# A change to a kernel

A Trainium2 kernel in Tile for eight cores. Each change is traced through the code before it is run; then its result is given, and at the end why.

## The inputs

From the reference program:

~~~python
kernel_name = 'mk_xattn_seq_d1_seqx_r2_9a43aa'
~~~

The reference program's inputs, by name, type and shape, before any split over the cores:

~~~text
x: bfloat16 [8, 512, 1024]
ctx_2048: bfloat16 [8, 512, 1024]
mask_Bx1xSxS2_ff0: bfloat16 [8, 1, 512, 512]
L0_xattn_Wq: bfloat16 [1024, 1024]
L0_xattn_bq: bfloat16 [1024]
L0_xattn_Wk: bfloat16 [1024, 256]
L0_xattn_bk: bfloat16 [256]
L0_xattn_Wv: bfloat16 [1024, 256]
L0_xattn_bv: bfloat16 [256]
L0_xattn_Wo: bfloat16 [1024, 1024]
L0_xattn_bo: bfloat16 [1024]
L0_xattn_gamma: bfloat16 [1024]
L0_xattn_beta: bfloat16 [1024]
~~~

## The kernel

This version passes the check below.

~~~python
import concourse.bass as bass
import concourse.tile as tile
from concourse import mybir
from concourse.libnrt import (
    PhysicalAddress,
    get_dma_mask_from_physical,
    logical_to_physical_core_id,
)
from concourse.masks import make_identity
from contextlib import ExitStack
F32 = mybir.dt.float32
BF16 = mybir.dt.bfloat16
ACT = mybir.ActivationFunctionType
ALU = mybir.AluOpType
AX = mybir.AxisListType
ENG = mybir.EngineType
CORES = ("core_a", "core_b", "hbm")
def input_shard_spec():
    return {
        "x": (CORES, None, None),
        "ctx_2048": (CORES, None, None),
        "mask_Bx1xSxS2_ff0": (CORES, None, None, None),
    }
def kernel(tc, ins, outs):
    nc = tc.nc
    out = outs[0]
    x = ins["x"]
    ctx = ins["ctx_2048"]
    mask = ins["mask_Bx1xSxS2_ff0"]
    Wq, bq = ins["L0_xattn_Wq"], ins["L0_xattn_bq"]
    Wk, bk = ins["L0_xattn_Wk"], ins["L0_xattn_bk"]
    Wv, bv = ins["L0_xattn_Wv"], ins["L0_xattn_bv"]
    Wo, bo = ins["L0_xattn_Wo"], ins["L0_xattn_bo"]
    gamma, beta = ins["L0_xattn_gamma"], ins["L0_xattn_beta"]
    SCALE = 1.0 / (32.0 ** 0.5)
    EPS = 1e-6
    es = ExitStack()
    with es:
        P1 = es.enter_context(tc.sbuf_pool(name="persist", bufs=1))
        WK = es.enter_context(tc.sbuf_pool(name="work", bufs=2))
        PT = es.enter_context(tc.sbuf_pool(name="ptp", bufs=10))
        PS_S = es.enter_context(tc.psum_pool(name="ps_s", bufs=5))
        PS_M = es.enter_context(tc.psum_pool(name="ps_m", bufs=3))
        xT = P1.tile([128, 8, 512], BF16, name="xT")
        cT = P1.tile([128, 8, 512], BF16, name="cT")
        wq = P1.tile([128, 8, 1024], BF16, name="wq")
        wk = P1.tile([128, 8, 256], BF16, name="wk")
        wv = P1.tile([128, 8, 256], BF16, name="wv")
        wo = P1.tile([128, 8, 1024], BF16, name="wo")
        qT = P1.tile([128, 8, 512], BF16, name="qT")
        kT = P1.tile([128, 2, 512], BF16, name="kT")
        v1 = P1.tile([128, 4, 8, 33], BF16, name="v1")
        em = P1.tile([128, 4, 512], BF16, name="em")
        xr = P1.tile([128, 4, 1024], BF16, name="xr")
        brow = P1.tile([10, 128], BF16, name="brow")
        bqk = P1.tile([128, 10], F32, name="bqk")
        bqt, bkt = bqk[:, 0:8], bqk[:, 8:10]
        bvb = P1.tile([128, 256], BF16, name="bvb")
        bob = P1.tile([128, 1024], BF16, name="bob")
        gab = P1.tile([128, 1024], BF16, name="gab")
        beb = P1.tile([128, 1024], BF16, name="beb")
        ident = P1.tile([128, 128], BF16, name="ident")
        recip = P1.tile([128, 4, 32], F32, name="recip")
        nhalf = P1.tile([128, 1], F32, name="nhalf")
        rmax = P1.tile([128, 4], F32, name="rmax")
        nmax = P1.tile([128, 4], F32, name="nmax")
        arena = P1.tile([128, 28, 1024], BF16, name="arena")
        wqr = arena[:, 0:8, :]
        mk = arena[:, 8:10, :].rearrange("p a n -> p (a n)").rearrange("p (c s) -> p c s", c=4)
        emn = arena[:, 10:12, :].rearrange("p a n -> p (a n)").rearrange("p (c s) -> p c s", c=4)
        make_identity(nc, ident[:])
        nc.vector.memset(nhalf[:], -0.5)
        nc.vector.memset(v1[:, :, :, 32:33], 1.0)
        def wview(W, c0, c1, b0=0, b1=8):
            return W[b0 * 128:b1 * 128, c0:c1].rearrange("(b p) n -> p b n", p=128)
        for a in range(2):
            nc.gpsimd.dma_start(
                out=brow[a * 4:a * 4 + 4, :].rearrange("j (g d) -> j g d", g=4),
                in_=bq[a * 512:(a + 1) * 512].rearrange("(g j d) -> j g d", g=4, j=4))
        nc.gpsimd.dma_start(out=brow[8:10, :], in_=bk.rearrange("(a r) -> a r", a=2))
        nc.sync.dma_start_transpose(out=cT[:, :, 0:256], in_=ctx[0, 0:256])
        nc.scalar.dma_start(out=wk[:, :, 0:128], in_=wview(Wk, 0, 128))
        nc.scalar.dma_start(out=wqr[:, 0:4, 0:512], in_=wview(Wq, 0, 512, 0, 4))
        nc.scalar.dma_start(out=wqr[:, 4:8, 0:512], in_=wview(Wq, 0, 512, 4, 8))
        nc.sync.dma_start_transpose(out=xT[:, :, 0:256], in_=x[0, 0:256])
        nc.scalar.dma_start(out=mk, in_=mask[0, 0].rearrange("(c p) s -> p c s", p=128))
        nc.sync.dma_start_transpose(out=cT[:, :, 256:512], in_=ctx[0, 256:512])
        nc.scalar.dma_start(out=wv[:], in_=wview(Wv, 0, 256))
        nc.scalar.dma_start(out=bvb[:], in_=bv[:].partition_broadcast(128))
        nc.scalar.dma_start(out=wk[:, :, 128:256], in_=wview(Wk, 128, 256))
        nc.sync.dma_start(out=wqr[:, :, 512:1024], in_=wview(Wq, 512, 1024))
        nc.sync.dma_start_transpose(out=xT[:, :, 256:512], in_=x[0, 256:512])
        nc.sync.dma_start(out=xr[:], in_=x[0].rearrange("(c p) n -> p c n", p=128))
        nc.sync.dma_start(out=bob[:], in_=bo[:].partition_broadcast(128))
        nc.sync.dma_start(out=wo[:], in_=wview(Wo, 0, 1024))
        nc.sync.dma_start(out=gab[:], in_=gamma[:].partition_broadcast(128))
        nc.sync.dma_start(out=beb[:], in_=beta[:].partition_broadcast(128))
        def misc(dt=F32, n=512):
            return PS_M.tile([128, n], dt, name="misc", tag="misc")
        def bias_prep():
            pb = misc(BF16, 1024)
            nc.tensor.transpose(pb[:, 0:10], brow[:], ident[0:10, 0:10])
            nc.vector.tensor_copy(out=bqk[:], in_=pb[:, 0:10])
        def mask_exp():
            nc.vector.tensor_reduce(out=rmax[:], in_=mk, op=ALU.max, axis=AX.X)
            nc.vector.tensor_scalar(out=nmax[:], in0=rmax[:], scalar1=-1.0, scalar2=None, op0=ALU.mult)
            for lc in range(4):
                nc.scalar.activation(emn[:, lc, :], mk[:, lc, :], ACT.Exp, bias=nmax[:, lc:lc + 1], scale=1.0)
        def mask_t(hf):
            pt = misc(BF16, 1024)
            for c2 in range(2):
                for lc in range(4):
                    c = hf * 2 + c2
                    nc.tensor.transpose(pt[:, (c2 * 4 + lc) * 128:(c2 * 4 + lc + 1) * 128],
                                        emn[:, lc, c * 128:(c + 1) * 128], ident[:])
            nc.vector.tensor_copy(out=em[:, hf * 2:hf * 2 + 2, :].rearrange("p c l -> p (c l)"), in_=pt[:])
        def perm_q(a, b2, eng):
            B = slice(b2 * 4, b2 * 4 + 4)
            src = wqr[:, B, a * 512:(a + 1) * 512].rearrange("p b (g j d) -> p b g j d", g=4, j=4)
            dst = wq[:, B, a * 512:(a + 1) * 512].rearrange("p b (j g d) -> p b g j d", g=4, j=4)
            for j in range(4):
                eng.tensor_copy(out=dst[:, :, :, j, :], in_=src[:, :, :, j, :])
        def evict_bias(dst, src, b, eng):
            if eng == "act":
                nc.scalar.activation(dst, src, ACT.Identity, bias=b, scale=1.0)
            else:
                nc.vector.tensor_scalar(out=dst, in0=src, scalar1=b, scalar2=None, op0=ALU.add)
        def proj_k(a, h, eng="dve"):
            H = slice(h * 256, h * 256 + 256)
            ps = misc()
            for b in range(8):
                nc.tensor.matmul(ps[:, 0:256], wk[:, b, a * 128:(a + 1) * 128], cT[:, b, H], start=b == 0, stop=b == 7)
            evict_bias(kT[:, a, H], ps[:, 0:256], bkt[:, a:a + 1], eng)
        def proj_q(a, j, h, eng="dve"):
            H = slice(h * 256, h * 256 + 256)
            ps = misc()
            for b in range(8):
                nc.tensor.matmul(ps[:, 0:256], wq[:, b, a * 512 + j * 128:a * 512 + (j + 1) * 128], xT[:, b, H],
                                 start=b == 0, stop=b == 7)
            evict_bias(qT[:, a * 4 + j, H], ps[:, 0:256], bqt[:, a * 4 + j:a * 4 + j + 1], eng)
        def proj_v(c):
            ps = misc()
            for b in range(8):
                nc.tensor.matmul(ps[:, 0:256], cT[:, b, c * 128:(c + 1) * 128], wv[:, b, :], start=b == 0, stop=b == 7)
            nc.vector.tensor_tensor(out=v1[:, c, :, 0:32], in0=ps[:, 0:256].rearrange("p (g d) -> p g d", d=32),
                                    in1=bvb[:].rearrange("p (g d) -> p g d", d=32), op=ALU.add)
        pts = {}
        def burst(lc, a, c):
            L = slice(lc * 128, (lc + 1) * 128)
            pt = PT.tile([128, 4, 512], BF16, name="pt", tag="pt")
            pts[lc, a, c] = pt
            sps = []
            for g in range(4):
                sp = PS_S.tile([128, 512], F32, name="sp", tag="sp")
                r = slice(32 * g, 32 * g + 32)
                nc.tensor.matmul(sp[:], kT[r, a, c * 128:(c + 1) * 128],
                                 qT[r, a * 4:a * 4 + 4, L], start=True, stop=True)
                sps.append(sp)
            for g in range(4):
                nc.scalar.activation(pt[:, g, :], sps[g][:], ACT.Exp, scale=SCALE)
            v = pt[:].rearrange("p g (j l) -> p (g j) l", j=4)
            e = em[:, c, L].unsqueeze(1).to_broadcast([128, 16, 128])
            eng = nc.gpsimd if c == 0 else nc.vector
            eng.tensor_tensor(out=v, in0=v, in1=e, op=ALU.mult)
        os_ = {}
        def pv(lc, a, gp):
            if a == 0 and gp == 0:
                os_[lc] = WK.tile([128, 1024], BF16, name="o", tag="o")
            o = os_[lc]
            ps = misc()
            for hh in range(8):
                g, j = gp * 2 + hh // 4, hh % 4
                for c in range(4):
                    nc.tensor.matmul(ps[:, hh * 33:hh * 33 + 33],
                                     pts[lc, a, c][:, g, j * 128:(j + 1) * 128], v1[:, c, a * 4 + g, :],
                                     start=c == 0, stop=c == 3)
            h0 = a * 16 + gp * 8
            pvv = ps[:, 0:264].rearrange("p (h e) -> p h e", e=33)
            nc.vector.reciprocal(recip[:, lc, h0:h0 + 8], pvv[:, :, 32])
            nc.vector.tensor_tensor(out=o[:, h0 * 32:(h0 + 8) * 32].rearrange("p (h d) -> p h d", d=32),
                                    in0=pvv[:, :, 0:32],
                                    in1=recip[:, lc, h0:h0 + 8].unsqueeze(2).to_broadcast([128, 8, 32]),
                                    op=ALU.mult)
        oTs, ys, sts = {}, {}, {}
        def otr(lc, a):
            if a == 0:
                oTs[lc] = WK.tile([128, 8, 128], BF16, name="oT", tag="oT")
            tp = misc(BF16, 1024)
            for b in range(4):
                nc.tensor.transpose(tp[:, b * 128:(b + 1) * 128],
                                    os_[lc][:, a * 512 + b * 128:a * 512 + (b + 1) * 128], ident[:])
            nc.vector.tensor_copy(out=oTs[lc][:, a * 4:a * 4 + 4, :].rearrange("p b l -> p (b l)"), in_=tp[:, 0:512])
        ops = {}
        def oproj(lc, n, b0, b1):
            N = slice(n * 512, (n + 1) * 512)
            if b0 == 0:
                ops[lc, n] = misc()
            ps = ops[lc, n]
            for b in range(b0, b1):
                nc.tensor.matmul(ps[:], oTs[lc][:, b, :], wo[:, b, N], start=b == 0, stop=b == 7)
            if b1 < 8:
                return
            if n == 0:
                ys[lc] = WK.tile([128, 1024], BF16, name="y", tag="y")
                sts[lc] = WK.tile([128, 2, 6], F32, name="st", tag="st")
            y, st = ys[lc], sts[lc]
            nc.vector.tensor_tensor(out=y[:, N], in0=ps[:], in1=xr[:, lc, N], op=ALU.add)
            nc.vector.bn_stats(out=st[:, n, :], in_=y[:, N])
            if n == 1:
                finish(lc)
        rank0 = {}
        def finish(lc):
            y, st = ys[lc], sts[lc]
            mv = WK.tile([128, 2], F32, name="mv", tag="mv")
            nc.vector.bn_aggr(out=mv[:], in_=st[:].rearrange("p a b -> p (a b)"))
            ve = WK.tile([128, 1], F32, name="ve", tag="ve")
            nc.vector.tensor_scalar(out=ve[:], in0=mv[:, 1:2], scalar1=EPS, scalar2=None, op0=ALU.add)
            rs = WK.tile([128, 1], F32, name="rs", tag="rs")
            nc.gpsimd.tensor_tensor(out=rs[:], in0=ve[:], in1=nhalf[:], op=ALU.pow)
            yo = WK.tile([128, 1024], BF16, name="yo", tag="yo")
            nc.vector.tensor_scalar(out=yo[:], in0=y[:], scalar1=mv[:, 0:1], scalar2=rs[:],
                                    op0=ALU.subtract, op1=ALU.mult)
            nc.vector.tensor_tensor(out=yo[:], in0=yo[:], in1=gab[:], op=ALU.mult)
            nc.vector.tensor_tensor(out=yo[:], in0=yo[:], in1=beb[:], op=ALU.add)
            send(lc, yo)
        coll = {}
        def send(lc, yo):
            cc = coll["cc"]
            sem = cc.sems[lc]
            R = slice(lc * 128, (lc + 1) * 128)
            for arm in tc.SwitchCoreId([ENG.Pool, ENG.SP], n=256):
                rank = arm.logical % 8
                root = logical_to_physical_core_id(arm.logical - rank, arm.node_id_4, trn_type="TRN2")
                if rank != 0:
                    pa = PhysicalAddress.from_phys(root, node_id=arm.node_id_4)
                    slot = (rank - 1) * 4 + lc
                    cc.remote_dma(
                        arena[:, slot, :], yo[:], remote_sem=sem, pid=pa.pnc, routing_id=pa.rid,
                        dma_engine_mask=get_dma_mask_from_physical(arm.pa.phys, root))
                else:
                    inc = 0
                    for r in range(1, 8):
                        src = logical_to_physical_core_id(arm.logical + r, arm.node_id_4, trn_type="TRN2")
                        inc += bin(get_dma_mask_from_physical(src, root)).count("1")
                    av = arena[:].rearrange("p (r c) n -> p r c n", c=4)[:, :, lc, :]
                    if lc == 0:
                        cc.wait_entry_barrier(synchronizes=[arena[:]])
                    nc.sync.dma_start(out=out[0, R, :], in_=yo[:])
                    cc.wait_inc(sem, inc, acquire=[av])
                    nc.sync.dma_start(out=out[1:8, R, :].rearrange("r p f -> p r f"), in_=av)
        units = [(0, 0), (1, 0), (0, 1), (1, 1), (2, 0), (2, 1), (3, 0), (3, 1)]
        bursts = [(lc, a, c) for lc, a in units for c in range(4)]
        work = []
        def add(cost, after, f, *args):
            work.append((cost, after, f, args))
        for c in range(4):
            add(1.1, 0, proj_v, c)
        add(1.1, 0, proj_k, 1, 0)
        add(1.1, 0, proj_k, 1, 1)
        for j in range(4):
            add(1.1, 0, proj_q, 1, j, 0)
        for gp in range(2):
            add(0.85, 5, pv, 0, 0, gp)
        for gp in range(2):
            add(0.85, 9, pv, 1, 0, gp)
        for j in range(4):
            add(1.1, 0, proj_q, 0, j, 1)
        for gp in range(2):
            add(0.85, 13, pv, 0, 1, gp)
        add(0.3, 14, otr, 0, 0)
        for j in range(2):
            add(1.1, 0, proj_q, 1, j, 1)
        add(0.3, 14, otr, 0, 1)
        for n in range(2):
            add(2.1, 15, oproj, 0, n, 0, 8)
        for j in range(2, 4):
            add(1.1, 0, proj_q, 1, j, 1)
        for gp in range(2):
            add(0.85, 17, pv, 1, 1, gp)
        add(0.3, 18, otr, 1, 0)
        for gp in range(2):
            add(0.85, 21, pv, 2, 0, gp)
        add(0.3, 18, otr, 1, 1)
        for n in range(2):
            add(2.1, 19, oproj, 1, n, 0, 8)
        for gp in range(2):
            add(0.85, 25, pv, 2, 1, gp)
        add(0.3, 25, otr, 2, 0)
        add(0.3, 26, otr, 2, 1)
        for n in range(2):
            add(2.1, 26, oproj, 2, n, 0, 8)
        for gp in range(2):
            add(0.85, 29, pv, 3, 0, gp)
        add(0.3, 30, otr, 3, 0)
        for n in range(2):
            add(1.05, 30, oproj, 3, n, 0, 4)
        for gp in range(2):
            add(0.85, 32, pv, 3, 1, gp)
        add(0.3, 32, otr, 3, 1)
        for n in range(2):
            add(1.05, 32, oproj, 3, n, 4, 8)
        with tc.manual_schedule(engines={ENG.PE}):
            for b2 in range(2):
                perm_q(0, b2, nc.vector)
            bias_prep()
            proj_k(0, 0)
            mask_exp()
            for j in range(4):
                proj_q(0, j, 0, "act" if j % 2 else "dve")
            proj_k(0, 1)
            mask_t(0)
            mask_t(1)
            burst(*bursts[0])
            for b2 in range(2):
                perm_q(1, b2, nc.vector)
            for lc in range(4):
                nc.gpsimd.tensor_tensor(out=xr[:, lc, :], in0=xr[:, lc, :], in1=bob[:], op=ALU.add)
            coll["cc"] = es.enter_context(
                tc.collective(replica_groups=[list(range(8))], shared_outs=[arena[:]], sems=4))
            total = sum(w[0] for w in work)
            done, wi = 0.0, 0
            for k in range(1, 33):
                target = total * k / 32.0
                while wi < len(work) and (k == 32 or (done < target and work[wi][1] <= k - 1)):
                    cost, after, f, args = work[wi]
                    f(*args)
                    done += cost
                    wi += 1
                if k < 32:
                    burst(*bursts[k])
~~~

## The check

Each version is built for the chip and then run in the instruction-level simulator with its race detector on. The run must end, and the outputs must be finite and agree with the reference within bounds. A version can fail by a data race, a semaphore race, a deadlock, NaN or inf, wrong values, a read of memory that it has not written, or a refusal by the build. The simulator fills memory that was never written with NaN and refuses most reads of bytes that still belong to an earlier tile. Tile gives a tile its slot at its first write; tiles of one tag take their slots in the order in which the code first writes them, while other ready work may be reordered; a deadlock over slots is found when the kernel is built.

## Change 1, to the kernel above

~~~diff
--- before.py
+++ after.py
@@ -79,15 +79,15 @@
                 in_=bq[a * 512:(a + 1) * 512].rearrange("(g j d) -> j g d", g=4, j=4))
         nc.gpsimd.dma_start(out=brow[8:10, :], in_=bk.rearrange("(a r) -> a r", a=2))
         nc.sync.dma_start_transpose(out=cT[:, :, 0:256], in_=ctx[0, 0:256])
-        nc.scalar.dma_start(out=wk[:, :, 0:128], in_=wview(Wk, 0, 128))
-        nc.scalar.dma_start(out=wqr[:, 0:4, 0:512], in_=wview(Wq, 0, 512, 0, 4))
-        nc.scalar.dma_start(out=wqr[:, 4:8, 0:512], in_=wview(Wq, 0, 512, 4, 8))
-        nc.sync.dma_start_transpose(out=xT[:, :, 0:256], in_=x[0, 0:256])
-        nc.scalar.dma_start(out=mk, in_=mask[0, 0].rearrange("(c p) s -> p c s", p=128))
+        nc.scalar.dma_start(out=wk[:], in_=wview(Wk, 0, 256))
         nc.sync.dma_start_transpose(out=cT[:, :, 256:512], in_=ctx[0, 256:512])
         nc.scalar.dma_start(out=wv[:], in_=wview(Wv, 0, 256))
         nc.scalar.dma_start(out=bvb[:], in_=bv[:].partition_broadcast(128))
-        nc.scalar.dma_start(out=wk[:, :, 128:256], in_=wview(Wk, 128, 256))
+        nc.scalar.dma_start(out=wqr[:, 0:4, 0:512], in_=wview(Wq, 0, 512, 0, 4))
+        nc.scalar.dma_start(out=wqr[:, 4:8, 0:512], in_=wview(Wq, 0, 512, 4, 8))
+        nc.sync.dma_start_transpose(out=xT[:, :, 0:128], in_=x[0, 0:128])
+        nc.sync.dma_start(out=mk, in_=mask[0, 0].rearrange("(c p) s -> p c s", p=128))
+        nc.sync.dma_start_transpose(out=xT[:, :, 128:256], in_=x[0, 128:256])
         nc.sync.dma_start(out=wqr[:, :, 512:1024], in_=wview(Wq, 512, 1024))
         nc.sync.dma_start_transpose(out=xT[:, :, 256:512], in_=x[0, 256:512])
         nc.sync.dma_start(out=xr[:], in_=x[0].rearrange("(c p) n -> p c n", p=128))
@@ -101,9 +101,10 @@
             pb = misc(BF16, 1024)
             nc.tensor.transpose(pb[:, 0:10], brow[:], ident[0:10, 0:10])
             nc.vector.tensor_copy(out=bqk[:], in_=pb[:, 0:10])
-        def mask_exp():
+        def mask_max():
             nc.vector.tensor_reduce(out=rmax[:], in_=mk, op=ALU.max, axis=AX.X)
             nc.vector.tensor_scalar(out=nmax[:], in0=rmax[:], scalar1=-1.0, scalar2=None, op0=ALU.mult)
+        def mask_exp():
             for lc in range(4):
                 nc.scalar.activation(emn[:, lc, :], mk[:, lc, :], ACT.Exp, bias=nmax[:, lc:lc + 1], scale=1.0)
         def mask_t(hf):
@@ -114,12 +115,16 @@
                     nc.tensor.transpose(pt[:, (c2 * 4 + lc) * 128:(c2 * 4 + lc + 1) * 128],
                                         emn[:, lc, c * 128:(c + 1) * 128], ident[:])
             nc.vector.tensor_copy(out=em[:, hf * 2:hf * 2 + 2, :].rearrange("p c l -> p (c l)"), in_=pt[:])
-        def perm_q(a, b2, eng):
+        def perm_q(a, b2, engs):
             B = slice(b2 * 4, b2 * 4 + 4)
             src = wqr[:, B, a * 512:(a + 1) * 512].rearrange("p b (g j d) -> p b g j d", g=4, j=4)
             dst = wq[:, B, a * 512:(a + 1) * 512].rearrange("p b (j g d) -> p b g j d", g=4, j=4)
             for j in range(4):
-                eng.tensor_copy(out=dst[:, :, :, j, :], in_=src[:, :, :, j, :])
+                if engs[j] == "act":
+                    nc.scalar.copy(dst[:, :, :, j, :], src[:, :, :, j, :])
+                else:
+                    eng = nc.vector if engs[j] == "dve" else nc.gpsimd
+                    eng.tensor_copy(out=dst[:, :, :, j, :], in_=src[:, :, :, j, :])
         def evict_bias(dst, src, b, eng):
             if eng == "act":
                 nc.scalar.activation(dst, src, ACT.Identity, bias=b, scale=1.0)
@@ -131,13 +136,22 @@
             for b in range(8):
                 nc.tensor.matmul(ps[:, 0:256], wk[:, b, a * 128:(a + 1) * 128], cT[:, b, H], start=b == 0, stop=b == 7)
             evict_bias(kT[:, a, H], ps[:, 0:256], bkt[:, a:a + 1], eng)
-        def proj_q(a, j, h, eng="dve"):
-            H = slice(h * 256, h * 256 + 256)
-            ps = misc()
-            for b in range(8):
-                nc.tensor.matmul(ps[:, 0:256], wq[:, b, a * 512 + j * 128:a * 512 + (j + 1) * 128], xT[:, b, H],
-                                 start=b == 0, stop=b == 7)
-            evict_bias(qT[:, a * 4 + j, H], ps[:, 0:256], bqt[:, a * 4 + j:a * 4 + j + 1], eng)
+        qps = {}
+        def proj_q(lc, a, j0, j1):
+            L = slice(lc * 128, (lc + 1) * 128)
+            if j0 == 0:
+                qps[lc, a] = misc()
+            ps = qps[lc, a]
+            for j in range(j0, j1):
+                for b in range(8):
+                    nc.tensor.matmul(ps[:, j * 128:(j + 1) * 128],
+                                     wq[:, b, a * 512 + j * 128:a * 512 + (j + 1) * 128], xT[:, b, L],
+                                     start=b == 0, stop=b == 7)
+            if j1 == 4:
+                nc.vector.tensor_tensor(out=qT[:, a * 4:a * 4 + 4, L],
+                                        in0=ps[:].rearrange("p (j l) -> p j l", j=4),
+                                        in1=bqt[:, a * 4:a * 4 + 4].unsqueeze(2).to_broadcast([128, 4, 128]),
+                                        op=ALU.add)
         def proj_v(c):
             ps = misc()
             for b in range(8):
@@ -158,7 +172,9 @@
                 sps.append(sp)
             for g in range(4):
                 nc.scalar.activation(pt[:, g, :], sps[g][:], ACT.Exp, scale=SCALE)
-            v = pt[:].rearrange("p g (j l) -> p (g j) l", j=4)
+        def mult(lc, a, c):
+            L = slice(lc * 128, (lc + 1) * 128)
+            v = pts[lc, a, c][:].rearrange("p g (j l) -> p (g j) l", j=4)
             e = em[:, c, L].unsqueeze(1).to_broadcast([128, 16, 128])
             eng = nc.gpsimd if c == 0 else nc.vector
             eng.tensor_tensor(out=v, in0=v, in1=e, op=ALU.mult)
@@ -250,81 +266,68 @@
                     nc.sync.dma_start(out=out[1:8, R, :].rearrange("r p f -> p r f"), in_=av)
         units = [(0, 0), (1, 0), (0, 1), (1, 1), (2, 0), (2, 1), (3, 0), (3, 1)]
         bursts = [(lc, a, c) for lc, a in units for c in range(4)]
-        work = []
-        def add(cost, after, f, *args):
-            work.append((cost, after, f, args))
-        for c in range(4):
-            add(1.1, 0, proj_v, c)
-        add(1.1, 0, proj_k, 1, 0)
-        add(1.1, 0, proj_k, 1, 1)
-        for j in range(4):
-            add(1.1, 0, proj_q, 1, j, 0)
-        for gp in range(2):
-            add(0.85, 5, pv, 0, 0, gp)
-        for gp in range(2):
-            add(0.85, 9, pv, 1, 0, gp)
-        for j in range(4):
-            add(1.1, 0, proj_q, 0, j, 1)
-        for gp in range(2):
-            add(0.85, 13, pv, 0, 1, gp)
-        add(0.3, 14, otr, 0, 0)
-        for j in range(2):
-            add(1.1, 0, proj_q, 1, j, 1)
-        add(0.3, 14, otr, 0, 1)
-        for n in range(2):
-            add(2.1, 15, oproj, 0, n, 0, 8)
-        for j in range(2, 4):
-            add(1.1, 0, proj_q, 1, j, 1)
-        for gp in range(2):
-            add(0.85, 17, pv, 1, 1, gp)
-        add(0.3, 18, otr, 1, 0)
-        for gp in range(2):
-            add(0.85, 21, pv, 2, 0, gp)
-        add(0.3, 18, otr, 1, 1)
-        for n in range(2):
-            add(2.1, 19, oproj, 1, n, 0, 8)
-        for gp in range(2):
-            add(0.85, 25, pv, 2, 1, gp)
-        add(0.3, 25, otr, 2, 0)
-        add(0.3, 26, otr, 2, 1)
-        for n in range(2):
-            add(2.1, 26, oproj, 2, n, 0, 8)
-        for gp in range(2):
-            add(0.85, 29, pv, 3, 0, gp)
-        add(0.3, 30, otr, 3, 0)
-        for n in range(2):
-            add(1.05, 30, oproj, 3, n, 0, 4)
-        for gp in range(2):
-            add(0.85, 32, pv, 3, 1, gp)
-        add(0.3, 32, otr, 3, 1)
-        for n in range(2):
-            add(1.05, 32, oproj, 3, n, 4, 8)
-        with tc.manual_schedule(engines={ENG.PE}):
-            for b2 in range(2):
-                perm_q(0, b2, nc.vector)
+        pos = {u: i for i, u in enumerate(units)}
+        items = []
+        done_at = {}
+        def item(key, cost, deps, first, due, f, *args):
+            items.append((key, cost, deps, first, due, f, args))
+        for u, (lc, a) in enumerate(units):
+            if u > 0:
+                for jh in range(2):
+                    item(("q", lc, a, jh), 1.05, [("q", lc, a, 0)] if jh else [], 0, 4 * u - 1,
+                         proj_q, lc, a, 2 * jh, 2 * jh + 2)
+            for gp in range(2):
+                item(("pv", lc, a, gp), 0.85, [], 4 * u + 5, 99, pv, lc, a, gp)
+            item(("t", lc, a), 0.3, [("pv", lc, a, 0), ("pv", lc, a, 1)], 0, 99, otr, lc, a)
+        for lc in range(4):
+            for n in range(2):
+                for h in range(2):
+                    item(("o", lc, n, h), 1.05, [("t", lc, h)] + ([("o", lc, n, 0)] if h else []) +
+                         ([("o", lc, 0, 1)] if n and lc < 3 else []), 0, 99, oproj, lc, n, h * 4, h * 4 + 4)
+        def run(it, slot):
+            items.remove(it)
+            done_at[it[0]] = slot
+            it[5](*it[6])
+        with tc.manual_schedule(engines={ENG.PE, ENG.DVE, ENG.Activation, ENG.Pool}):
             bias_prep()
-            proj_k(0, 0)
+            for h in range(2):
+                for a in range(2):
+                    proj_k(a, h)
+            perm_q(0, 0, ["dve"] * 4)
+            for c in range(4):
+                proj_v(c)
+            perm_q(0, 1, ["dve", "act", "dve", "act"])
+            proj_q(0, 0, 0, 4)
+            burst(*bursts[0])
+            mask_max()
             mask_exp()
-            for j in range(4):
-                proj_q(0, j, 0, "act" if j % 2 else "dve")
-            proj_k(0, 1)
+            burst(*bursts[1])
             mask_t(0)
             mask_t(1)
-            burst(*bursts[0])
+            mult(*bursts[0])
             for b2 in range(2):
-                perm_q(1, b2, nc.vector)
+                perm_q(1, b2, ["pool", "pool", "pool", "pool"])
             for lc in range(4):
                 nc.gpsimd.tensor_tensor(out=xr[:, lc, :], in0=xr[:, lc, :], in1=bob[:], op=ALU.add)
             coll["cc"] = es.enter_context(
                 tc.collective(replica_groups=[list(range(8))], shared_outs=[arena[:]], sems=4))
-            total = sum(w[0] for w in work)
-            done, wi = 0.0, 0
-            for k in range(1, 33):
-                target = total * k / 32.0
-                while wi < len(work) and (k == 32 or (done < target and work[wi][1] <= k - 1)):
-                    cost, after, f, args = work[wi]
-                    f(*args)
-                    done += cost
-                    wi += 1
-                if k < 32:
-                    burst(*bursts[k])
+            total = sum(it[1] for it in items) - 4.2
+            spent = 0.0
+            for k in range(1, 32):
+                target = total * k / 31.0
+                while True:
+                    ready = [it for it in items if it[3] <= k
+                             and all(d in done_at and (done_at[d] < k or d[0] == "q") for d in it[2])]
+                    urgent = [it for it in ready if it[4] <= k + 1]
+                    if not urgent and (spent >= target or not ready):
+                        break
+                    pick = min(urgent or ready, key=lambda it: (
+                        it[4] - 8 if it[0][0] == "q" and it[4] < k + 6 else
+                        {"pv": 0, "t": 1, "o": 2, "q": 3}[it[0][0]] + 40, it[4]))
+                    spent += pick[1]
+                    run(pick, k)
+                mult(*bursts[k])
+                if k < 31:
+                    burst(*bursts[k + 1])
+            while items:
+                run(items[0], 99)
~~~

### Trace

1. Hunks in order.
   - Loads: `wk` becomes one DMA. `xT[:, :, 0:256]` splits into two transposes, and `mk` moves to the sync queue.
   - Mask: `mask_max` is split from `mask_exp` (`rmax`, `nmax`).
   - `perm_q(a, b2, engs)` picks an engine per j, writing `wq` from `wqr`.
   - `proj_q(lc, a, j0, j1)` covers one 128-row block. It holds a `misc` tile in `qps[lc, a]` between calls and evicts `qT` with one broadcast add.
   - `mult` is split from `burst` (tag `pt`).
   - The static `work` list becomes `items` with a greedy picker. `manual_schedule` now names PE, DVE, Activation and Pool.

2. Loads. `wk[:]` receives `wview(Wk, 0, 256)`, shape [128, 8, 256], matching the tile. `xT` is covered by columns 0:128, 128:256 and 256:512. All DMA transposes stay on `nc.sync`, so there is one transposing stream. The bytes are complete.

3. Mask order. `mask_max()` precedes `mask_exp()`, which precedes `mask_t(0)`, `mask_t(1)` and `mult(*bursts[0])`. `rmax`, `nmax`, `emn` and `em` are each written before their first read. `burst(*bursts[1])` before `mask_t` does not read `em`.

4. `perm_q`. Source and destination are SBUF on DVE, Activation and Pool, so Pool touches no PSUM. Half `a = 0` is complete before `proj_q(0, 0, 0, 4)`. Half `a = 1` is issued before the loop's first a = 1 projection. Legal.

5. `proj_q` in one bank. Four j groups write columns j*128 to j*128+127 of one 2 KiB bank. Does `start` of group j = 1 spoil group j = 0? The Trainium skill's PSUM page says a `first_mm` clears written bits over the bank, not data. Group j has run all eight b before j+1 starts, so nothing of it accumulates afterwards. The eviction has one PSUM input, `ps`; `bqt` is SBUF. Shapes are [128, 4, 128]. Closed.

6. `misc` budget. `PS_M` has `bufs=3`; each tile is [128, 512] F32 or [128, 1024] BF16, one 2 KiB bank. With five `sp` banks, all eight are used. Tiles can stay open between items: `q` after its first half (`if j0 == 0: qps[lc, a] = misc()`, evicted only at `j1 == 4`), and `o` after h = 0 (`if b0 == 0: ops[lc, n] = misc()`, with `if b1 < 8: return`). The dependency `[("o", lc, 0, 1)] if n and lc < 3` limits n within one lc, but not different lc. Can three be open when a `pv` comes up? The picker has to be run.

7. Constants. Costs: q 14 × 1.05 = 14.7; pv 16 × 0.85 = 13.6; t 8 × 0.3 = 2.4; o 16 × 1.05 = 16.8. The sum is 47.5, less 4.2 gives 43.3, so the target is 1.3968k. Keys: pv 40, t 41, o 42, q 43, except that q gets due − 8 when due < k + 6. q due is 4u − 1. Below, qu.h is half h of unit u.

8. Slots 1 to 7.
   - k=1 (1.397): q1.0, q1.1; spent 2.10.
   - k=2 (2.794): q2.0; 3.15.
   - k=3 (4.190): q2.1; 4.20.
   - k=4 (5.587): q3.0, q3.1; 6.30.
   - k=5 (6.984): pv(0,0,0); 7.15.
   - k=6 (8.381): pv(0,0,1), then q4.0; 9.05. t(0,0) is not ready, since its dependency needs `done_at[d] < k`.
   - k=7 (9.777): t(0,0), q4.1; 10.40.

   At most one `misc` tile is left open at any slot end so far.

9. Slots 8 to 12.
   - k=8 (11.174): o(0,0,0), key 42 against q5.0 at 43; 11.45. `ops[0, 0]` is open until o(0,0,1), which needs t(0,1).
   - k=9 (12.571): pv(1,0,0) to 12.30, pv(1,0,1) to 13.15. One open, two free to rotate.
   - k=10 (13.968): t(1,0) to 13.45, then q5.0 (due 19 is not below 16, key 43) to 14.50. Open: o00, q5.
   - k=11 (15.365): o(1,0,0), key 42, before q5.1 at 43; 15.55. Open: o00, q5, o10, all three slots.
   - k=12 (16.761): q5.1 (key 43, earliest due) needs no new tile and closes q5; 16.60. That is below 16.761, so q6.0 is picked too; 17.65. It takes the freed slot. Open: o00, o10, q6.

10. Slot 13 (18.158). Unit 2 is (0, 1), with `first` = 4·2+5 = 13, so pv(0,1,0) is ready at key 40. q6.1 has due 23; 23 < 19 is false, so its key is 43, and it is not urgent since 23 ≤ 14 is false. The pick is pv(0,1,0), which calls `ps = misc()`. Who can free a slot?
    - o00 is read by the add after o(0,0,1), which needs t(0,1), which needs this very pv.
    - o10 needs o(1,0,1), hence t(1,1), hence pv(1,1), `first` 17.
    - q6 needs q6.1, coded after this pv.

    Could PE run q6.1 ahead? `tc.manual_schedule(engines={ENG.PE, ...})` keeps PE in code order, so the pv matmul stands in front. No slot is ever released: a closed wait cycle.

11. Remaining places. Before slot 13, could `pt` block sooner? Burst 10 is coded at the end of k=9 and reuses burst 0's slot. Both pv of unit 0 are coded by k=6, so it is free. Burst 13, at the end of k=12, likewise needs only unit 0. `o` and `oT` have two slots for lc 0 and 1, and lc 2 is not reached. The collective's unseen insides do not enter this cycle.

12. Weighing. Loads, mask, permutation and bank sharing hold. The `misc` cycle at slot 13 follows from fixed arithmetic and fixed PE order, so it is certain on every schedule, and slot allocation should find it while the kernel is built. The forecast is a deadlock over the three `misc` banks, with pv(0,1,0) waiting behind o(0,0), o(1,0) and q of unit 6.

Verdict before the run: it deadlocks (chance of passing: 4 in 100).

### Result

The version deadlocked.

~~~text
concourse.bass_interp.DeadlockException: Deadlock detected!
Tile misc_874 (needed by I-875, InstMatmult from kernel.py::190) is waiting for a slot of tag 'misc' (without tag= or offset=, a tile's tag is its name) of pool 'ps_m' (bufs=3); all of that tag's slots are held by misc_665, misc_807, misc_843.
If the tiles on a line above must be live at the same time, raise bufs= for their tag or give some of them another tag.
Core 0, ins I-876, InstMatmult from kernel.py::190 deadlocked waiting for instruction I-875, InstMatmult from kernel.py::190 to start in instruction I-876
Core 0, ins I-877, InstMatmult from kernel.py::190 deadlocked waiting for instruction I-876, InstMatmult from kernel.py::190 to start in instruction I-877
Core 0, ins I-882, InstMatmult from kernel.py::190 deadlocked waiting for instruction I-881, InstMatmult from kernels/tile_own_f
~~~

## Trying a fix

Step 10 found this: `misc_874` is the tile of pv(0,1,0), and `misc_665`, `misc_807`, `misc_843` are o00, o10 and q6. A repair must keep one slot rotating. Chaining each row block's `oproj` start behind the previous block's last half leaves one such tile open while `q` items remain.

~~~diff
--- before.py
+++ after.py
@@ -284,5 +284,6 @@
                 for h in range(2):
                     item(("o", lc, n, h), 1.05, [("t", lc, h)] + ([("o", lc, n, 0)] if h else []) +
-                         ([("o", lc, 0, 1)] if n and lc < 3 else []), 0, 99, oproj, lc, n, h * 4, h * 4 + 4)
+                         ([("o", lc, 0, 1)] if n and lc < 3 else []) +
+                         ([("o", lc - 1, 1, 1)] if lc and not h else []), 0, 99, oproj, lc, n, h * 4, h * 4 + 4)
         def run(it, slot):
             items.remove(it)
~~~

Rerun, the picker leaves at most o00 and one `q` tile open, so pv(0,1,0) at slot 13 takes the third bank. The `q` items end at slot 15. Row block 0's last `oproj` falls in slot 19, before t(2,0) at slot 22 reuses `oT`; every `pt` reuse follows its two `pv`. At the end o(3,0) and o(3,1) are open with one bank rotating. Faults hidden behind the deadlock, in the collective or ordering, remain the risk. Chance of passing: 87 in 100.

The patched version passed the check.

The pass confirms that chaining `oproj` across row blocks removes the slot cycle and that no second fault stood behind it; the patched version was not run on a chip. It cures the fault. At slot 13 the patched picker has only o00 open, since q5 is closed at slot 11 and q6 is opened and closed within slot 12, so pv(0,1,0) has two banks to choose from and not only a third. It gives up starting `o(1,0)` at slot 11, now slot 20, and keeps blocks from overlapping even after slot 15, when every `q` is closed. A limit on open tiles in the picker's `ready` list was another place.

## Why change 1 failed

The rule comes from code and message: halves left open must leave a slot for work that must run before they close. `manual_schedule` keeps PE in code order, so a closing half coded later cannot come forward. The starting kernel closed each `q` in one call and split only `oproj` of lc 3, which left one slot.

On a chip. The build stops while the instructions are being ordered, so no program exists and nothing reaches a chip.

The trace in hindsight. The forecast was right. Step 10 decided it, resting on the slot run of steps 8 and 9; the sums recount to 43.3, or 1.3968 per slot, with 17.65 spent after k=12 against a target of 18.158 at k=13. The result settles the doubt of step 6, whether three tiles can be open when a `pv` comes up, and the question in step 10 of PE running ahead.

To carry over. When a change splits work so that a pool tile stays open between items picked by a greedy rule, run the picker slot by slot and count the open tiles of that tag against `bufs`, with the engine's fixed order deciding whether a closing half can come before the next request.
